# A change to a kernel

A Trainium2 kernel in raw Bass. Each change is traced through the code before it is run; then its result is given, and at the end why.

## The inputs

From the reference program:

~~~python
kernel_name = 'mk_flamingo_gated_d4_seqx_r8_f7ed8c'
~~~

The reference program's inputs, by name, type and shape:

~~~text
x: float32 [4, 256, 128]
ctx_1024: float32 [4, 256, 128]
_lenS2: int32 [4]
mask_BxS_bf1: bool [4, 256]
mask_Bx1xSxS2_if1: int32 [4, 1, 256, 256]
g_xattn: float32 [4]
g_ffn: float32 [4]
L0_xattn_Wq: float32 [128, 128]
L0_ffn_Wr: float32 [8, 128]
L0_ffn_W1: float32 [8, 128, 512]
L0_ffn_b1: float32 [8, 512]
L0_ffn_W2: float32 [8, 512, 128]
L0_ffn_b2: float32 [8, 128]
L1_ffn_router_W: float32 [128, 15]
L1_ffn_router_b: float32 [15]
L1_ffn_sW1: float32 [128, 128]
L1_ffn_sb1: float32 [128]
L1_ffn_sW2: float32 [128, 128]
L1_ffn_sb2: float32 [128]
L1_ffn_eW1: float32 [15, 128, 128]
L1_ffn_eb1: float32 [15, 128]
L1_ffn_eW2: float32 [15, 128, 128]
L1_ffn_eb2: float32 [15, 128]
L2_xattn_attn_norm_w: float32 [2, 128]
L2_xattn_Wq: float32 [2, 128, 1024]
L2_xattn_Wk: float32 [2, 128, 1024]
L2_xattn_Wv: float32 [2, 128, 1024]
L2_xattn_Wo: float32 [2, 1024, 128]
L2_xattn_bo: float32 [2, 128]
L2_xattn_cross_norm_w: float32 [2, 128]
L2_xattn_cWq: float32 [2, 128, 1024]
L2_xattn_cWk: float32 [2, 128, 1024]
L2_xattn_cWv: float32 [2, 128, 1024]
L2_xattn_cWo: float32 [2, 1024, 128]
L2_xattn_cbo: float32 [2, 128]
L2_xattn_ff_norm_w: float32 [2, 128]
L2_xattn_ff_w1: float32 [2, 128, 512]
L2_xattn_ff_b1: float32 [2, 512]
L2_xattn_ff_w2: float32 [2, 512, 128]
L2_xattn_ff_b2: float32 [2, 128]
L2_xattn_norm_out_w: float32 [128]
L2_xattn_proj_w: float32 [128, 128]
L2_xattn_proj_b: float32 [128]
L2_ffn_weight: float32 [128, 128]
L3_xattn_Wq: float32 [128, 128]
L3_xattn_bq: float32 [128]
L3_xattn_Wk: float32 [128, 128]
L3_xattn_bk: float32 [128]
L3_xattn_Wv: float32 [128, 128]
L3_xattn_bv: float32 [128]
L3_xattn_Wo: float32 [128, 128]
L3_xattn_bo: float32 [128]
L3_ffn_router_w: float32 [8, 128]
L3_ffn_rg: float32 [8, 128, 512]
L3_ffn_ru: float32 [8, 128, 512]
L3_ffn_rd: float32 [8, 512, 128]
L3_ffn_sg: float32 [128, 1024]
L3_ffn_su: float32 [128, 1024]
L3_ffn_sd: float32 [1024, 128]
~~~

## The kernel

This version passes the check below. Parts that the changes do not touch are left out, as marked.

~~~python
from contextlib import ExitStack
import concourse.bass as bass
from concourse import mybir
from concourse.alu_op_type import AluOpType as ALU
F32 = mybir.dt.float32
F32R = mybir.dt.float32r
BF16 = mybir.dt.bfloat16
I32 = mybir.dt.int32
U8 = mybir.dt.uint8
ACT = mybir.ActivationFunctionType
AX = mybir.AxisListType
P = 128
B, S, D = 4, 256, 128
HALVES = 2
NB = B // HALVES
QT = S // P
NT = NB * QT
TOK = NT * P
TILES = B * S // P
HEADS = 16
DK = D // HEADS
PAD = 32
GN = D * PAD // DK // P
DH = 64
INNER = HEADS * DH
FT = INNER // P
ROT = 32
FF = 512
E1, K1 = 15, 3
E3, K3 = 8, 2
CAP = int(1.25 * B * S / E3)
HIGH_BITS = -4096
LOWEST = -3.0e38
MASKED = -1.0e30
NORM_LAG, TURN_LAG, MIX_LAG, OUT_LAG = 2, 3, 5, 6
NS, NTB = 3, 3
FILL = 3
TAIL_FILL = 10
RING = {1: 4, 2: 6, 4: 8}
SEMS = 24
class Core:
    def __init__(self):
        self.stage = 0
    def semaphores(self, nc, names):
        self.stage += 1
        before = self.sems[(self.stage + 1) % 2]
        nc.gpsimd.sem_clear(range(before[0].num, before[-1].num + 1))
        return self.sems[self.stage % 2][:len(names)]
def allocate(nc, ctx):
    c = Core()
    c.constants = nc.alloc_semaphore("constants_loaded")
    c.attn_loaded = [nc.alloc_semaphore(f"attn_loaded_{j}") for j in range(2)]
    c.ff_loaded = nc.alloc_semaphore("ff_loaded")
    c.sems = [[nc.alloc_semaphore(f"set{j}_{i}") for i in range(SEMS)] for j in range(2)]
    def sb(name, shape, dt=F32):
        return ctx.enter_context(nc.sbuf_tensor(name, shape, dt))
    c.ident = sb("ident", [P, P])
    c.ident_bf = sb("ident_bf", [P, P], BF16)
    c.ones_bf = sb("ones_bf", [P, P], BF16)
    c.tri_bf = sb("tri_bf", [P, P], BF16)
    c.iota = sb("iota", [P, S])
    c.fill_bf = c.iota[:, :].bitcast(BF16)
    c.slot = sb("slot", [P, 2])
    c.rope = sb("rope", [P, QT, 2 * ROT])
    c.gate = sb("gate", [P, 8])
    c.x = sb("x_res", [P, NT, D])
    c.u = sb("u_res", [P, NT, D])
    c.y = sb("y_norm", [P, TILES, D])
    c.xT = sb("xT", [P, TOK])
    c.ctx = sb("ctx_tok", [P, NT, D])
    c.ctxT = sb("ctxT", [P, TOK])
    c.stats = sb("stats", [P, TILES, 6])
    c.mv = sb("mv", [P, TILES, 2])
    c.rstd = sb("rstd", [P, TILES])
    c.msq = sb("msq", [P, TILES])
    c.newton = sb("newton", [P, TILES])
    c.scaled = sb("scaled", [P, TILES])
    with nc.sbuf_tensor("qparts", [P, GN, TOK], F32R) as c.qparts, \
            nc.sbuf_tensor("kparts", [P, GN, TOK], F32R) as c.kparts:
        pass
    c.qT = sb("qT", [P, FT, TOK])
    with nc.sbuf_tensor("disp", [P, 2, TILES, CAP], F32R) as c.disp:
        pass
    c.kT = sb("kT", [P, FT, TOK])
    c.v = sb("v_tok", [P, NT, INNER])
    c.oT = sb("oT", [P, FT, TOK])
    c.roped = sb("roped", [P, 2, INNER])
    c.rot = sb("rot_tmp", [P, HEADS, ROT])
    c.probsT = sb("probsT", [P, 8, 2 * S])
    c.probs = c.roped[:, :, :].rearrange("p j (r t k) -> p (j r) t k", r=2, t=QT)
    c.whole, c.low = (c.roped[:, j, :].rearrange("p (i n) -> p i n", i=2) for j in range(2))
    c.parts = sb("parts", [P, 4])
    c.b3low = sb("b3low", [P, 2, GN])
    c.ones = sb("ones", [P, PAD])
    c.inv = c.rot[:, :, :].rearrange("p h r -> p (h r)")[:, 0:S]
    c.mx = sb("row_max", [P, 3, QT])
    c.nmx = sb("neg_max", [P, 3, QT])
    c.rsum = sb("row_sum", [P, 3, QT])
    c.rinv = sb("row_inv", [P, 3, QT])
    c.len_i = sb("len_i", [P, NB], I32)
    c.len_f = sb("len_f", [P, NB])
    c.mask_u8 = sb("mask_u8", [P, NB, S], U8)
    c.mask_i32 = sb("mask_i32", [P, NT, S], I32)
    c.m_len = sb("m_len", [P, NB, S])
    c.m_causal = sb("m_causal", [P, QT, S])
    c.pick = c.m_causal[0:E3, :, :].rearrange("p t k -> p (t k)").bitcast(BF16).rearrange("p (e n) -> p e n", e=E3)
    c.m_key = sb("m_key", [P, NB, S])
    c.m_full = c.mask_i32[:, :, :].bitcast(F32)
    c.raw = c.v[:, 0, :].rearrange("p (j n) -> p j n", n=P)
    c.rows = c.v[0:7 + E1 + 1 + 3 * FF // P, 1, 0:D]
    c.brows, c.bspread = c.v[0:3, 2, 0:D], c.v[0:3, 3, 0:GN * P]
    c.w0 = sb("w0_pad", [P, GN * P])
    c.w0r = sb("w0_rep", [P, GN * P])
    c.wr0 = sb("wr0", [P, 8])
    c.w1_0 = sb("w1_0", [P, FF])
    c.w2_0 = sb("w2_0", [P, FF // P, D])
    c.b2_0 = sb("b2_0", [P, D])
    c.wr1 = sb("wr1", [P, E1])
    c.br1 = sb("br1", [P, E1])
    c.ew1 = sb("ew1", [P, E1 + 1, D])
    c.ew2 = sb("ew2", [P, E1 + 1, D])
    c.eb2 = sb("eb2", [E1 + 1, D])
    c.wa = sb("w_attn", [P, 2, 4 * INNER])
    c.wff1 = sb("wff1", [P, FF])
    c.wff2 = sb("wff2", [P, FF // P, D])
    c.bff2 = sb("bff2", [P, D])
    c.bo2 = sb("bo2", [P, 4, D])
    cols = sb("columns", [P, 7 + E1 + 1 + 3 * FF // P])
    c.cols, at = cols, 0
    c.nw, at = cols[:, at:at + 7], at + 7
    c.eb1, at = cols[:, at:at + E1 + 1], at + E1 + 1
    c.b1_0, at = cols[:, at:at + FF // P], at + FF // P
    c.bff1 = cols[:, at:at + 2 * FF // P].rearrange("p (l f) -> p l f", l=2)
    c.proj = sb("proj", [P, D])
    c.projb = sb("projb", [P, D])
    c.signT = sb("signT", [P, D])
    c.neg = sb("neg", [P, D])
    c.w3 = sb("w3_pad", [P, 3, GN * P])
    c.b3 = sb("b3_pad", [P, 3, GN])
    c.wo3 = sb("wo3_pad", [P, GN, D])
    c.bo3 = sb("bo3", [P, D])
    c.lg = sb("logits", [P, TILES, 16])
    c.ex = sb("router_exp", [P, TILES, 16])
    c.rm = sb("router_max", [P, TILES])
    c.rs = sb("router_sum", [P, TILES])
    c.pr = sb("router_probs", [P, TILES, 16])
    c.top = sb("router_top", [P, TILES, 8])
    c.rest = sb("router_rest", [P, TILES, 16])
    c.sel = sb("router_sel", [P, TILES, 16])
    c.cw = sb("router_w", [P, TILES, 16])
    c.cwT = sb("router_wT", [16, TOK])
    c.acc = sb("acc", [P, NT, D])
    c.wr3 = sb("wr3", [P, E3])
    c.selb = sb("sel_bf", [P, TILES, E3], BF16)
    c.before = sb("sel_before", [P, TILES, E3], BF16)
    c.x3 = sb("x3", [P, TILES, D])
    c.ps = [ctx.enter_context(nc.psum_tensor(f"bank{i}", [P, 512], F32)) for i in range(8)]
    return c
class Chain:
    def __init__(self, eng, sem):
        self.eng, self.sem, self.n = eng, sem, 0
    def mark(self, ins):
        self.n += 1
        ins.then_inc(self.sem, 1)
    def link(self, ins):
        self.mark(ins)
        self.eng.wait_ge(self.sem, self.n)
def stage_setup(nc, c, A):
    n_rows = c.cols.shape[1]
    with ExitStack() as ctx:
        loaded, consts, wt, wt_free, turned, chain_v, chain_g = c.semaphores(nc, (
                "su_loaded", "su_consts", "su_transposed", "su_spread", "su_bank_free", "su_dve", "su_pool"))
        loads = [0]
        block = ctx.enter_context(nc.Block())
        @block.sync
        def _(sp):
            def load(dst, src):
                sp.dma_start(dst, src).then_inc(loaded, 16)
                loads[0] += 16
            raw = c.raw
            load(raw[:, 0, :], A["L0_xattn_Wq"])
            load(raw[:, 1, :], A["L3_xattn_Wq"])
            load(raw[:, 2, :], A["L3_xattn_Wk"])
            load(raw[:, 3, :], A["L3_xattn_Wv"])
            load(raw[:, 4, :], A["L3_xattn_Wo"])
            load(raw[:, 5, :], A["L2_ffn_weight"])
            load(raw[0:8, 6, :], A["L0_ffn_Wr"])
            load(raw[0:8, 7, :], A["L3_ffn_router_w"])
            load(c.gate[:, 0:4], A["g_xattn"].partition_broadcast(P))
            load(c.gate[:, 4:8], A["g_ffn"].partition_broadcast(P))
            load(c.parts[:, :], A["part_table"])
            for j, n in enumerate(("bq", "bk", "bv")):
                load(c.brows[j:j + 1, :], A["L3_xattn_" + n].rearrange("(a n) -> a n", a=1))
            at = 0
            for src in (A["L2_xattn_attn_norm_w"], A["L2_xattn_cross_norm_w"], A["L2_xattn_ff_norm_w"],
                        A["L2_xattn_norm_out_w"].rearrange("(a n) -> a n", a=1),
                        A["L1_ffn_eb1"], A["L1_ffn_sb1"].rearrange("(a n) -> a n", a=1),
                        A["L0_ffn_b1"][7].rearrange("(a n) -> a n", n=D),
                        A["L2_xattn_ff_b1"].rearrange("l (a n) -> (l a) n", n=D)):
                load(c.rows[at:at + src.shape[0], :], src)
                at += src.shape[0]
            sp.wait_ge(loaded, loads[0])
        @block.gpsimd
        def _(pool):
            g = Chain(pool, chain_g)
            g.mark(pool.memset(c.ident[:, :], 0.0))
            g.mark(pool.memset(c.ident_bf[:, :], 0.0))
            g.mark(pool.memset(c.tri_bf[:, :], 1.0))
            g.mark(pool.memset(c.m_causal[:, :, :], 0.0))
            g.mark(pool.memset(c.ones[:, :], 1.0))
            g.link(pool.memset(c.ones_bf[:, :], 1.0))
            for m in (c.ident, c.ident_bf):
                pool.affine_select(out=m[:, :], in_=m[:, :], compare_op=ALU.not_equal, fill=1.0, base=0,
                                   pattern=[[-1, P]], channel_multiplier=1).then_inc(consts, 1)
            pool.affine_select(out=c.tri_bf[:, :], in_=c.tri_bf[:, :], compare_op=ALU.is_ge, fill=0.0, base=0,
                               pattern=[[1, P]], channel_multiplier=-1)
            pool.affine_select(out=c.m_causal[:, :, :], in_=c.m_causal[:, :, :], compare_op=ALU.is_ge, fill=MASKED,
                               base=0, pattern=[[P, QT], [-1, S]], channel_multiplier=1)
            pool.iota(c.iota[:, :], pattern=[[1, S]], base=0, channel_multiplier=0,
                      allow_small_or_imprecise_dtypes=True)
            pool.iota(c.slot[:, :], pattern=[[P, 2]], base=0, channel_multiplier=1,
                      allow_small_or_imprecise_dtypes=True)
        @block.tensor
        def _(pe):
            pe.wait_ge(consts, 2)
            pe.wait_ge(loaded, loads[0])
            for j in range(8):
                n = P if j < 6 else 8
                pe.transpose(c.ps[j][:, 0:n], c.raw[0:n, j, :], c.ident[0:n, 0:n]).then_inc(wt, 1)
            pe.wait_ge(wt_free, 2)
            pe.wait_ge(turned, 1)
            for g in range(GN):
                pe.transpose(c.ps[4][:, g * P:(g + 1) * P], c.oT[:, 0, g * P:(g + 1) * P],
                             c.ident[:, :]).then_inc(wt, 1)
                pe.transpose(c.ps[5][:, g * 3:(g + 1) * 3], c.bspread[:, g * P:(g + 1) * P],
                             c.ident[0:3, 0:3]).then_inc(wt, 1)
            pe.transpose(c.ps[6][:, 0:n_rows], c.rows[:, :], c.ident[0:n_rows, 0:n_rows]).then_inc(wt, 1)
        @block.vector
        def _(dve):
# ... lines 240 to 244 left out
            def spread(dst, src):
                return dve.tensor_copy(dst.rearrange("p (h d) -> p h d", d=PAD)[:, :, 0:DK],
                                       src.rearrange("p (h d) -> p h d", d=DK))
# ... lines 248 to 275 left out
            def keep(dst, src):
                act.dma_start(dst, src).then_inc(c.constants, 16)
                later.append(dst)
# ... lines 279 to 304 left out
        def _(sp):
            def rows(a):
                return a.rearrange("b (t p) f -> p (b t) f", p=P)[:, bass.ds(half * NT, NT), :]
            sp.dma_start(c.x[:, :, :], rows(A["x"])).then_inc(loaded_x, 16)
            sp.dma_start(c.ctx[:, :, :], rows(A["ctx_1024"])).then_inc(loaded_ctx, 16)
            sp.dma_start(c.len_i[:, :], A["_lenS2"][bass.ds(half * NB, NB)].partition_broadcast(P)).then_inc(loaded, 16)
            sp.dma_start(c.mask_u8[:, :, :],
                         A["mask_BxS_bf1"][bass.ds(half * NB, NB), :].partition_broadcast(P)).then_inc(loaded, 16)
            sp.dma_start(c.mask_i32[:, :, :],
                         A["mask_Bx1xSxS2_if1"].rearrange("b a (t p) k -> p (b a t) k", p=P)[:, bass.ds(half * NT, NT), :]
                         ).then_inc(loaded, 16)
            sp.wait_ge(loaded, 48)
        @block.tensor
        def _(pe):
            pe.wait_ge(loaded_ctx, 16)
            for t in range(NT):
                pe.transpose(c.ps[0][:, t * P:(t + 1) * P], c.ctx[:, t, :], c.ident[:, :]).then_inc(tr, 1)
            pe.wait_ge(turned, 1)
            norm.pe(pe, c)
        @block.scalar
        def _(act):
            act.wait_ge(tr, NT)
            act.copy(c.ctxT[:, :], c.ps[0][:, :]).then_inc(turned, 1)
            norm.act(act, c)
# ... lines 329 to 342 left out
def rsqrt_steps(dve, v, c, n):
    ms, r, t, q = c.msq[:, 0:n], c.rstd[:, 0:n], c.newton[:, 0:n], c.scaled[:, 0:n]
    v.link(dve.tensor_scalar(r.bitcast(I32), ms.bitcast(I32), -0.5, float(0x5F1FFFF9), ALU.mult, ALU.add))
    v.link(dve.tensor_tensor(t, r, r, ALU.mult))
    v.link(dve.scalar_tensor_tensor(out=t, in0=t, scalar=-0.703952253, in1=ms, op0=ALU.mult, op1=ALU.mult))
    v.link(dve.scalar_tensor_tensor(out=r, in0=t, scalar=0.703952253 * 2.38924456, in1=r, op0=ALU.add, op1=ALU.mult))
    v.mark(dve.tensor_scalar(q, r, 0.375, None, ALU.mult))
    v.link(dve.tensor_tensor(t, r, r, ALU.mult))
    v.link(dve.tensor_tensor(t, t, ms, ALU.mult))
    v.link(dve.scalar_tensor_tensor(out=t, in0=t, scalar=-10.0 / 3.0, in1=t, op0=ALU.add, op1=ALU.mult))
    v.link(dve.scalar_tensor_tensor(out=r, in0=t, scalar=5.0, in1=q, op0=ALU.add, op1=ALU.mult))
# ... lines 354 to 378 left out
class Values:
    NAMES = ("va_done", "va_copied")
    def __init__(self, w, cols, loaded=None):
        self.w, self.loaded = w, loaded
        self.jobs = [(t, m * TOK) for t in range(NT) for m in range(cols // TOK)]
    def take(self, sems):
        self.done, self.copied = sems
    def pe(self, pe, c, first, last):
        if first == 0 and self.loaded:
            pe.wait_ge(*self.loaded)
        for i in range(first, last):
            t, m = self.jobs[i]
            if i >= 2:
                pe.wait_ge(self.copied, i - 1)
            pe.matmul(c.ps[4 + i % 2][:, :], c.ctxT[:, t * P:(t + 1) * P], self.w[:, m:m + TOK],
                      start=True, stop=True).then_inc(self.done, 1)
    def act(self, act, c, first, last):
        for i in range(first, last):
            t, m = self.jobs[i]
            act.wait_ge(self.done, i + 1)
            act.copy(c.v[:, t, m:m + TOK], c.ps[4 + i % 2][:, :]).then_inc(self.copied, 1)
class Norm:
    NAMES = ("nm_ready", "nm_inner", "nm_transposed") + Values.NAMES
    def __init__(self, src, kind, weight=None, inner=False, values=None):
        self.src, self.kind, self.weight, self.inner, self.values = src, kind, weight, inner, values
        self.early = len(values.jobs) * 3 // 4 if values else 0
    def take(self, sems):
        self.ready, self.ready_u, self.turned, *rest = sems
        if self.values:
            self.values.take(rest)
    def dve(self, dve, v, c):
        s = self.src
        if self.inner:
            norm_steps(dve, v, c, s, c.u, NT, "layer", self.ready_u, stats=False)
            dve.wait_ge(self.ready_u, NT)
            s = c.u
        norm_steps(dve, v, c, s, c.y, NT, self.kind, self.ready, stats=self.inner)
    def pe(self, pe, c):
        if self.values:
            self.values.pe(pe, c, 0, self.early)
        for t in range(NT):
            pe.wait_ge(self.ready, t + 1)
            pe.transpose(c.ps[6 + t // 2][:, (t % 2) * P:(t % 2 + 1) * P], c.y[:, t, :],
                         c.ident[:, :]).then_inc(self.turned, 1)
        if self.values:
            self.values.pe(pe, c, self.early, len(self.values.jobs))
    def act(self, act, c):
        if self.values:
            self.values.act(act, c, 0, self.early)
        for j in range(NT // 2):
            act.wait_ge(self.turned, 2 * j + 2)
            act.activation(c.xT[:, j * 2 * P:(j + 1) * 2 * P], c.ps[6 + j][:, 0:2 * P], ACT.Copy,
                           scale=1.0 if self.weight is None else self.weight)
        if self.values:
            self.values.act(act, c, self.early, len(self.values.jobs))
def residual_stats(dve, v, c, res, t, at):
    dve.wait_ge(v.sem, at)
    v.mark(dve.bn_stats(c.stats[:, t, :], res[:, t, :]))
def keep_clock(pe, c, bank, n):
    for _ in range(n):
        pe.matmul(bank[:, 0:S], c.ones_bf[:, :], c.fill_bf[:, 0:S], start=True, stop=True)
def background_loads(block, fetch, awaited):
    @block.sync
    def _(sp):
        for dst, src, sem in fetch:
            sp.dma_start(dst, src).then_inc(sem, 16)
        for sem, n in awaited:
            sp.wait_ge(sem, n)
def stage_narrow_qkv(nc, c, wq, wk, bias, fetch=(), awaited=()):
    with ExitStack() as ctx:
        done, freed, whole, low, high, joined = c.semaphores(nc, (
            "nq_done", "nq_freed", "nq_whole", "nq_low", "nq_high", "nq_joined"))
        block = ctx.enter_context(nc.Block())
        background_loads(block, fetch, awaited)
        jobs = [(c.kparts, wk, c.ctxT, 1, g) for g in range(GN)] + [(c.qparts, wq, c.xT, 0, g) for g in range(GN)]
        @block.tensor
        def _(pe):
            for i, (_, w, x, _, g) in enumerate(jobs):
                pe.matmul(c.ps[i][:, :], w[:, g * P:(g + 1) * P], x[:, :], start=True, stop=True).then_inc(done, 1)
            pe.wait_ge(freed, 1)
            keep_clock(pe, c, c.ps[0], TAIL_FILL)
        @block.scalar
        def _(act):
            for i, (dst, _, _, j, g) in enumerate(jobs):
                act.wait_ge(done, i + 1)
                if i >= 2:
                    act.wait_ge(joined, i - 1)
                b = 0.0 if bias is None else bias[:, j, g:g + 1]
                bl = 0.0 if bias is None else c.b3low[:, j, g:g + 1]
                act.activation(c.whole[:, i % 2, :], c.ps[i][:, :], ACT.Identity, bias=b).then_inc(whole, 1)
                act.activation(c.low[:, i % 2, :], c.ps[i][:, :], ACT.Identity, bias=bl,
                               scale=c.parts[:, 2 * j:2 * j + 1]).then_inc(freed, 1)
        @block.vector
        def _(dve):
            for i, (dst, _, _, j, g) in enumerate(jobs):
                dve.wait_ge(whole, i + 1)
                w = c.whole[:, i % 2, :].bitcast(I32)
                dve.tensor_scalar(w, w, HIGH_BITS, None, ALU.bitwise_and).then_inc(high, 1)
                dve.wait_ge(high, i + 1)
                dve.wait_ge(freed, i + 1)
                dve.scalar_tensor_tensor(out=dst[:, g, :], in0=c.whole[:, i % 2, :], scalar=c.parts[:, 2 * j + 1:2 * j + 2],
                                         in1=c.low[:, i % 2, :], op0=ALU.mult, op1=ALU.add).then_inc(joined, 1)
def stage_wide_qkv(nc, c, w, cross, fetch=()):
    kv = c.ctxT if cross else c.xT
    wq, wk, wv = (w[:, j * INNER:(j + 1) * INNER] for j in range(3))
    with ExitStack() as ctx:
        proj, passed, vdone, roped, rchain, tr, tfree = c.semaphores(nc, (
            "wq_proj", "wq_passed", "wq_vcopied", "wq_roped", "wq_dve", "wq_transposed", "wq_tfree"))
        block = ctx.enter_context(nc.Block())
        background_loads(block, fetch, ())
        units = [(j, t) for t in range(NT) for j in range(2)]
        n = len(units)
        @block.tensor
        def _(pe):
            for i in range(n + 1):
                if i < n:
                    j, t = units[i]
                    x = kv if j else c.xT
                    if i >= 2:
                        pe.wait_ge(roped, i - 1)
                        pe.wait_ge(passed, i - 1)
                    for m in range(2):
                        mm = pe.matmul(c.ps[2 * (i % 2) + m][:, :], x[:, t * P:(t + 1) * P],
                                       (wk if j else wq)[:, m * 512:(m + 1) * 512], start=True, stop=True)
                    mm.then_inc(proj, 1)
                    if j and not cross:
                        if t:
                            pe.wait_ge(vdone, t)
                        for m in range(2):
                            mm = pe.matmul(c.ps[6 + m][:, :], kv[:, t * P:(t + 1) * P], wv[:, m * 512:(m + 1) * 512],
                                           start=True, stop=True)
                        mm.then_inc(proj, 1)
                if i >= 1:
                    k = i - 1
                    pe.wait_ge(roped, k + 1)
                    pe.wait_ge(passed, k + 1)
                    for m in range(2):
                        if 2 * k + m >= 2:
                            pe.wait_ge(tfree, 2 * k + m - 1)
                        for f in range(4):
                            mm = pe.transpose(c.ps[4 + m][:, f * P:(f + 1) * P],
                                              c.roped[:, k % 2, (4 * m + f) * P:(4 * m + f + 1) * P], c.ident[:, :])
                        mm.then_inc(tr, 1)
            keep_clock(pe, c, c.ps[0], TAIL_FILL)
        @block.scalar
        def _(act):
            def transposed_out(k):
                j, t = units[k]
                for m in range(2):
                    act.wait_ge(tr, 2 * k + m + 1)
                    act.copy((c.kT if j else c.qT)[:, 4 * m:4 * m + 4, t * P:(t + 1) * P],
                             c.ps[4 + m][:, :].rearrange("p (f n) -> p f n", f=4)).then_inc(tfree, 1)
            for i in range(n + 1):
                if i < n:
                    j, t = units[i]
                    act.wait_ge(proj, i + 1 if cross else i + t + 1)
                    if i >= 2:
                        act.wait_ge(tr, 2 * i - 2)
                    for m in range(2):
                        act.wait_ge(rchain, 6 * i + 3 * (m + 1))
                        cp = act.copy(c.roped[:, i % 2, m * 512:(m + 1) * 512]
                                      .rearrange("p (h d) -> p h d", d=DH)[:, :, ROT:DH],
                                      c.ps[2 * (i % 2) + m][:, :].rearrange("p (h d) -> p h d", d=DH)[:, :, ROT:DH])
                    cp.then_inc(passed, 1)
                    if j and not cross:
                        act.wait_ge(proj, i + t + 2)
                        for m in range(2):
                            cp = act.copy(c.v[:, t, m * 512:(m + 1) * 512], c.ps[6 + m][:, :])
                        cp.then_inc(vdone, 1)
                if i >= 1:
                    transposed_out(i - 1)
        @block.vector
        def _(dve):
            v = Chain(dve, rchain)
            half = ROT // 2
            for i, (j, t) in enumerate(units):
                dve.wait_ge(proj, i + 1 if cross else i + t + 1)
                if i >= 2:
                    dve.wait_ge(tr, 2 * i - 2)
                if i >= 1:
                    dve.wait_ge(roped, i)
                cos = c.rope[:, t % QT, 0:ROT]
                sin = c.rope[:, t % QT, ROT:2 * ROT]
                def over_heads(a):
                    return a.rearrange("p (h d) -> p h d", h=1).to_broadcast([P, HEADS // 2, a.shape[-1]])
                for m in range(2):
                    src = c.ps[2 * (i % 2) + m][:, :].rearrange("p (h d) -> p h d", d=DH)
                    dst = c.roped[:, i % 2, m * 512:(m + 1) * 512].rearrange("p (h d) -> p h d", d=DH)
                    tmp = c.rot[:, m * 8:(m + 1) * 8, :]
                    v.mark(dve.tensor_tensor(dst[:, :, 0:ROT], src[:, :, 0:ROT], over_heads(cos), ALU.mult))
                    v.mark(dve.tensor_tensor(tmp[:, :, 0:half], src[:, :, half:ROT], over_heads(sin[:, 0:half]),
                                             ALU.mult))
                    v.mark(dve.tensor_tensor(tmp[:, :, half:ROT], src[:, :, 0:half], over_heads(sin[:, half:ROT]),
                                             ALU.mult))
                dve.wait_ge(v.sem, v.n)
                full = c.roped[:, i % 2, :].rearrange("p (h d) -> p h d", d=DH)[:, :, 0:ROT]
                dve.tensor_tensor(full, full, c.rot[:, :, :], ALU.add).then_inc(roped, 1)
def stage_heads(nc, c, units, per_group, scale, out_bias=None, late=False):
    n = len(units)
    split = per_group // 2
    ring = RING[per_group]
    with ExitStack() as ctx:
        scored, mchain, biased, exped, inverted, normed, turned, copied, mixed, out_free = c.semaphores(nc, (
            "hd_scored", "hd_max", "hd_negmax", "hd_exp", "hd_inverted", "hd_normed", "hd_turned", "hd_copied",
            "hd_mixed", "hd_outfree"))
        block = ctx.enter_context(nc.Block())
        scores = [c.ps[i] for i in range(NS)]
        turns = [c.ps[NS + i] for i in range(NTB)]
        outs = [c.ps[6 + i] for i in range(2)]
        @block.tensor
        def _(pe):
            for i in range(n + MIX_LAG + split):
                if i < n:
                    q, k, _, _, _, _ = units[i]
                    if i >= NS:
                        pe.wait_ge(exped, 2 * (i - NS + 1))
                    for t in range(QT):
                        mm = pe.matmul(scores[i % NS][:, t * S:(t + 1) * S], q(t), k, start=True, stop=True)
                    mm.then_inc(scored, 1)
                if i < TURN_LAG:
                    keep_clock(pe, c, outs[1], FILL)
                if 0 <= i - TURN_LAG < n:
                    j = i - TURN_LAG
                    pe.wait_ge(exped if late else normed, QT * (j + 1))
                    if j >= NTB:
                        pe.wait_ge(copied, j - NTB + 1)
                    for kt in range(QT):
                        for t in range(QT):
                            mm = pe.transpose(turns[j % NTB][:, kt * S + t * P:kt * S + (t + 1) * P],
                                              c.probs[:, j % 4, t, kt * P:(kt + 1) * P], c.ident[:, :])
                    mm.then_inc(turned, 1)
                for step in range(2):
                    j = i - MIX_LAG - step * split
                    if j < 0 or j >= n or j % per_group != per_group - 1:
                        continue
                    g = j // per_group
                    if step == 0:
                        pe.wait_ge(copied, j + 1)
                        if g >= 2:
                            pe.wait_ge(out_free, g - 1)
                    at = slice(S, 2 * S) if late and step else slice(0, S)
                    for kt in range(QT) if late else (step,):
                        for u in range(g * per_group, (g + 1) * per_group):
                            _, _, v, rows, _, _ = units[u]
                            mm = pe.matmul(outs[g % 2][rows, at], c.ones[:, :] if late and step else v(kt),
                                           c.probsT[:, u % ring, kt * S:(kt + 1) * S],
                                           start=(kt == 0), stop=(kt == QT - 1))
                    if step:
                        mm.then_inc(mixed, 1)
        @block.vector
        def _(dve):
            for i in range(n + OUT_LAG + split + (per_group - 1 if late else 0)):
                if i < n:
                    mask = units[i][4]
                    dve.wait_ge(scored, i + 1)
                    if i >= 3:
                        dve.wait_ge(exped, 2 * (i - 2))
                    if mask is None:
                        dve.tensor_reduce(c.mx[:, i % 3, :], scores[i % NS][:, :].rearrange("p (t k) -> p t k", t=QT),
                                          AX.X, ALU.max).then_inc(mchain, QT)
                    else:
                        for t in range(QT):
                            s = scores[i % NS][:, t * S:(t + 1) * S]
                            dve.tensor_tensor_reduce(s, s, mask(t), 1.0, LOWEST, ALU.add, ALU.max,
                                                     c.mx[:, i % 3, t:t + 1]).then_inc(mchain, 1)
                j = i - NORM_LAG
                if 0 <= j < n and not late:
                    dve.wait_ge(exped, 2 * (j + 1))
                    dve.reciprocal(c.rinv[:, j % 3, :], c.rsum[:, j % 3, :]).then_inc(inverted, 1)
                o = i - OUT_LAG - split - (per_group - 1)
                if late and o >= 0:
                    g, piece = o // per_group, o % per_group
                    at = slice(piece * S // per_group, (piece + 1) * S // per_group)
                    if piece == 0:
                        dve.wait_ge(mixed, g + 1)
                        if g:
                            dve.wait_ge(out_free, g)
                    dve.reciprocal(c.inv[:, at], outs[g % 2][:, S:2 * S][:, at]).then_inc(inverted, 1)
                if i < n:
                    dve.wait_ge(mchain, QT * (i + 1))
                    dve.tensor_scalar(c.nmx[:, i % 3, :], c.mx[:, i % 3, :], -scale, None, ALU.mult).then_inc(biased, 1)
                if 0 <= j < n and not late:
                    dve.wait_ge(inverted, j + 1)
                    for t in range(QT):
                        dve.tensor_scalar(c.probs[:, j % 4, t, :], c.probs[:, j % 4, t, :], c.rinv[:, j % 3, t:t + 1],
                                          None, ALU.mult).then_inc(normed, 1)
                j = i - OUT_LAG - split
                if late and o % per_group == per_group - 1 and o >= 0:
                    g, dst = o // per_group, units[o][5]
                    dve.wait_ge(inverted, o + 1)
                    dve.tensor_tensor(dst, outs[g % 2][:, 0:S], c.inv[:, :], ALU.mult).then_inc(out_free, 1)
                    if out_bias is not None:
                        dve.wait_ge(out_free, g + 1)
                        dve.tensor_scalar(dst, dst, out_bias(g), None, ALU.add)
                if not late and j >= 0 and j % per_group == per_group - 1:
                    g = j // per_group
                    dve.wait_ge(mixed, g + 1)
                    dve.tensor_copy(units[j][5], outs[g % 2][:, 0:S]).then_inc(out_free, 1)
        @block.scalar
        def _(act):
            for i in range(n + TURN_LAG):
                if i < n:
                    act.wait_ge(biased, i + 1)
                    if i >= 4:
                        act.wait_ge(turned, i - 3)
                    if i >= 3 and not late:
                        act.wait_ge(inverted, i - 2)
                    for t in range(QT):
                        act.activation(c.probs[:, i % 4, t, :], scores[i % NS][:, t * S:(t + 1) * S], ACT.Exp,
                                       bias=c.nmx[:, i % 3, t:t + 1], scale=scale,
                                       accum_out=None if late else c.rsum[:, i % 3, t:t + 1]).then_inc(exped, 1)
                j = i - TURN_LAG
                if j >= 0:
                    act.wait_ge(turned, j + 1)
                    if j >= ring:
                        act.wait_ge(mixed, (j - ring) // per_group + 1)
                    act.copy(c.probsT[:, j % ring, :], turns[j % NTB][:, :]).then_inc(copied, 1)
def narrow_units(c, mask):
    def unit(b, h):
        g, r = h // 4, PAD * (h % 4)
        return (lambda t: c.qparts[r:r + PAD, g, (b * QT + t) * P:(b * QT + t + 1) * P],
                c.kparts[r:r + PAD, g, b * S:(b + 1) * S],
                lambda kt: c.v[:, b * QT + kt, g * P + r:g * P + r + PAD],
                slice(r, r + PAD), lambda t: mask(b, t), c.oT[:, g, b * S:(b + 1) * S])
    return [unit(b, h) for b in range(NB) for h in range(HEADS)]
def wide_units(c, mask):
    def unit(b, h):
        g, r = h // 2, DH * (h % 2)
        return (lambda t: c.qT[r:r + DH, g, (b * QT + t) * P:(b * QT + t + 1) * P],
                c.kT[r:r + DH, g, b * S:(b + 1) * S],
                lambda kt: c.v[:, b * QT + kt, h * DH:(h + 1) * DH],
                slice(r, r + DH), mask and (lambda t: mask(b, t)), c.oT[:, g, b * S:(b + 1) * S])
    return [unit(b, h) for b in range(NB) for h in range(HEADS)]
def single_units(c):
    def unit(b):
        return (lambda t: c.xT[:, (b * QT + t) * P:(b * QT + t + 1) * P], c.ctxT[:, b * S:(b + 1) * S],
                lambda kt: c.ctx[:, b * QT + kt, :], slice(0, P), lambda t: c.m_causal[:, t, :],
                c.oT[:, 0, b * S:(b + 1) * S])
    return [unit(b) for b in range(NB)]
def stage_turn_back(nc, c, groups, width, gate, norm):
    with ExitStack() as ctx:
        tr, chain_v, *nsems = c.semaphores(nc, ("tb_turned", "tb_dve") + Norm.NAMES)
        norm.take(nsems)
        block = ctx.enter_context(nc.Block())
        @block.tensor
        def _(pe):
            for t in range(NT):
                for g in range(groups):
                    mm = pe.transpose(c.ps[t][:, g * P:(g + 1) * P], c.oT[:, g, t * P:(t + 1) * P], c.ident[:, :])
                mm.then_inc(tr, 1)
            norm.pe(pe, c)
        @block.scalar
        def _(act):
            norm.act(act, c)
        @block.vector
        def _(dve):
            v = Chain(dve, chain_v)
            for t in range(NT):
                dve.wait_ge(tr, t + 1)
                src = c.ps[t][:, 0:groups * P]
                dst = c.x[:, t, :]
                if width < P:
                    src = src.rearrange("p (h d) -> p h d", d=PAD)[:, :, 0:width]
                    dst = dst.rearrange("p (h d) -> p h d", d=width)
                v.mark(dve.scalar_tensor_tensor(out=dst, in0=src, scalar=gate, in1=dst, op0=ALU.mult, op1=ALU.add))
            for t in range(NT):
                residual_stats(dve, v, c, c.x, t, t + 1)
            norm.dve(dve, v, c)
def stage_out(nc, c, w, tiles, res, bias, gate, norm=None, fetch=(), awaited=(), keep=None):
    with ExitStack() as ctx:
        done, chain_v, *nsems = c.semaphores(nc, ("op_done", "op_dve") + Norm.NAMES)
        block = ctx.enter_context(nc.Block())
        background_loads(block, fetch, awaited)
        if norm:
            norm.take(nsems)
        @block.tensor
        def _(pe):
            for t in range(NT):
                for f in range(tiles):
                    mm = pe.matmul(c.ps[t][:, 0:D], c.oT[:, f, t * P:(t + 1) * P], w[:, f, :],
                                   start=(f == 0), stop=(f == tiles - 1))
                mm.then_inc(done, 1)
            if norm:
                norm.pe(pe, c)
        @block.scalar
        def _(act):
            if norm:
                norm.act(act, c)
        @block.vector
        def _(dve):
            v = Chain(dve, chain_v)
            add_residual(dve, v, c, done, res, bias, gate, norm)
            if keep is not None:
                dve.wait_ge(v.sem, v.n)
                dve.tensor_copy(keep, res[:, :, :])
def add_residual(dve, v, c, done, res, bias, gate, norm):
    for t in range(NT):
        dve.wait_ge(done, t + 1)
        if bias is None:
            v.mark(dve.scalar_tensor_tensor(out=res[:, t, :], in0=c.ps[t][:, 0:D], scalar=gate(t), in1=res[:, t, :],
                                            op0=ALU.mult, op1=ALU.add))
# ... lines 780 to 818 left out
        def _(act):
            for f in range(nf):
                act.wait_ge(up, f + 1)
                act.activation(c.qT[:, f, :], c.ps[4 + f][:, :], ACT.Gelu, bias=b1[:, f:f + 1]).then_inc(act_done, 1)
            if routed:
                act.wait_ge(centred, 1)
                act.activation(c.ex[:, 0:NT, 0:e], c.lg[:, 0:NT, 0:e], ACT.Exp).then_inc(exped, 1)
            norm.act(act, c)
        @block.vector
        def _(dve):
            v = Chain(dve, chain_v)
            if routed:
                dve.wait_ge(logits, 1)
                v.link(dve.tensor_copy(c.lg[:, 0:NT, 0:e],
                                       c.ps[0][:, 0:16 * NT].rearrange("p (t e) -> p t e", e=16)[:, :, 0:e]))
                softmax_steps(dve, v, c, NT, e, centred, exped)
                v.link(dve.tensor_scalar(c.cw[:, 0:NT, 0:1], c.pr[:, 0:NT, e - 1:e], c.gate[:, 4:5], None, ALU.mult))
            add_residual(dve, v, c, done, res, b2, gate, norm)
def softmax_steps(dve, v, c, n, e, logits_to, exped):
    lg, ex, pr = (a[:, 0:n, 0:e] for a in (c.lg, c.ex, c.pr))
    def wide(a):
        return a[:, 0:n].rearrange("p (n a) -> p n a", a=1).to_broadcast([P, n, e])
    v.link(dve.tensor_reduce(c.rm[:, 0:n], lg, AX.X, ALU.max))
    dve.tensor_tensor(lg, lg, wide(c.rm), ALU.subtract).then_inc(logits_to, 1)
    dve.wait_ge(exped, 1)
    v.link(dve.tensor_reduce(c.rs[:, 0:n], ex, AX.X, ALU.add))
    v.link(dve.reciprocal(c.rs[:, 0:n], c.rs[:, 0:n]))
    v.link(dve.tensor_tensor(pr, ex, wide(c.rs), ALU.mult))
def top_steps(dve, v, c, n, e, k):
    for t in range(n):
        v.mark(dve.max(c.top[:, t, :], c.pr[:, t, 0:e]))
    dve.wait_ge(v.sem, v.n)
    for j in range(k, 8):
        v.mark(dve.memset(c.top[:, 0:n, j:j + 1], -2.0))
    dve.wait_ge(v.sem, v.n)
    for t in range(n):
        v.mark(dve.match_replace(c.rest[:, t, 0:e], c.top[:, t, :], c.pr[:, t, 0:e], -1.0))
    dve.wait_ge(v.sem, v.n)
    v.link(dve.tensor_scalar(c.sel[:, 0:n, 0:e], c.rest[:, 0:n, 0:e], -1.0, None, ALU.is_equal))
# ... lines 858 to 871 left out
            def up_proj(e):
                if e >= 2:
                    pe.wait_ge(act_done, e - 1)
                pe.matmul(c.ps[2 + e % 2][:, :], c.ew1[:, e, :], c.xT[:, :], start=True, stop=True).then_inc(up, 1)
# ... lines 876 to 897 left out
        def _(act):
            act.wait_ge(centred, 1)
            act.activation(c.ex[:, 0:NT, 0:E1], c.lg[:, 0:NT, 0:E1], ACT.Exp).then_inc(exped, 1)
            for e in range(ne):
                act.wait_ge(up, e + 1)
                if e >= 2:
                    act.wait_ge(down, e - 1)
                act.activation(c.qT[:, e % 2, :], c.ps[2 + e % 2][:, :], ACT.Relu, bias=c.eb1[:, e:e + 1]).then_inc(act_done, 1)
            act.wait_ge(wt, 1)
            act.copy(c.cwT[:, :], c.ps[1][0:ne, :]).then_inc(wtc, 1)
            norm.act(act, c)
# ... lines 909 to 942 left out
        def _(pe):
            for t in range(NT):
                pe.matmul(c.ps[t][:, 0:D], c.xT[:, t * P:(t + 1) * P], w, start=True, stop=True).then_inc(done, 1)
            norm.pe(pe, c)
        @block.scalar
        def _(act):
            norm.act(act, c)
        @block.vector
        def _(dve):
            add_residual(dve, Chain(dve, chain_v), c, done, c.x, bias, lambda t: gate, norm)
SHARED = 2
def expert_weights(c, k):
    w = c.wa[:, k % 2, :]
    return w[:, 0:FF], w[:, FF:2 * FF], w[:, 2 * FF:3 * FF].rearrange("p (f n) -> p f n", n=D)
def expert_loads(c, A, k):
    if k < SHARED:
        a = k * FF
        srcs = (A["L3_ffn_sg"][:, a:a + FF], A["L3_ffn_su"][:, a:a + FF], A["L3_ffn_sd"][a:a + FF, :])
    else:
        srcs = (A["L3_ffn_rg"][k - SHARED], A["L3_ffn_ru"][k - SHARED], A["L3_ffn_rd"][k - SHARED])
    g, u, d = expert_weights(c, k)
    sem = c.attn_loaded[k % 2]
    return [(g, srcs[0], sem), (u, srcs[1], sem), (d, srcs[2].rearrange("(f p) n -> p f n", p=P), sem)]
def over_experts(a):
    return a[:, :].rearrange("p (n a) -> p n a", a=1).to_broadcast([P, TILES, E3])
def expert_slots(dve, c, e):
    place = last_buffers(c)[2]
    for t in range(TILES):
        last = dve.tensor_scalar(c.disp[:, e % 2, t, :], c.iota[:, 0:CAP], place[:, t, e:e + 1], None, ALU.is_equal)
    return last
def last_buffers(c):
    return c.y, c.kT[:, 5:7, :], c.rest[:, :, 0:E3], c.cwT[0:E3, :].bitcast(BF16)
def stage_route3(nc, c, A):
# ... lines 976 to 980 left out
    with ExitStack() as ctx:
# ... lines 982 to 988 left out
        def _(sp):
            for k in range(SHARED + 1):
                if k == SHARED:
                    sp.wait_ge(down, 2)
                for dst, src, sem in expert_loads(c, A, k):
                    sp.dma_start(dst, src).then_inc(sem, 16)
        @block.tensor
        def _(pe):
            def up_proj(first, last):
                for n in range(first, last):
                    k, s = steps[n // nf]
                    f = n % nf
                    g, u, _ = expert_weights(c, k)
                    if n % (2 * nf) == 0:
                        pe.wait_ge(c.attn_loaded[k], 48)
                    if n >= 2:
                        pe.wait_ge(hsem, n - 1)
                    x = xallT[:, s, :]
                    pe.matmul(c.ps[n % 2][:, :], g[:, f * P:(f + 1) * P], x, start=True, stop=True).then_inc(gsem, 1)
                    pe.matmul(c.ps[2 + n % 2][:, :], u[:, f * P:(f + 1) * P], x, start=True, stop=True).then_inc(usem, 1)
            def down_proj(i):
                k, _ = steps[i]
                pe.wait_ge(hsem, nf * (i + 1))
                if i >= 2:
                    pe.wait_ge(used, NT * (i - 1))
                for t in range(NT):
                    for f in range(nf):
                        mm = pe.matmul(c.ps[4 + i % 2][:, t * P:(t + 1) * P],
                                       hidden[:, (i % 2) * nf + f, t * P:(t + 1) * P],
                                       expert_weights(c, k)[2][:, f, :], start=(f == 0), stop=(f == nf - 1))
                mm.then_inc(down, 1)
# ... lines 1020 to 1054 left out
        def _(act):
            def gates(first, last):
                for n in range(first, last):
                    act.wait_ge(gsem, n + 1)
                    if n >= 2:
                        act.wait_ge(hsem, n - 1)
                    act.activation(c.probsT[:, n % 2, :], c.ps[n % 2][:, :], ACT.Silu).then_inc(silu, 1)
            for j in range(2):
                act.wait_ge(xturned, j + 1)
# ... lines 1064 to 1077 left out
        def _(dve):
            v = Chain(dve, chain_v)
            def gated(first, last):
                for n in range(first, last):
                    i = n // nf
                    dve.wait_ge(silu, n + 1)
                    dve.wait_ge(usem, n + 1)
                    if i >= 2:
                        dve.wait_ge(down, i - 1)
                    dve.tensor_tensor(hidden[:, (i % 2) * nf + n % nf, :], c.ps[2 + n % 2][:, :], c.probsT[:, n % 2, :],
                                      ALU.mult).then_inc(hsem, 1)
            def add(i):
                dve.wait_ge(down, i + 1)
                if i >= 2:
                    dve.wait_ge(used, NT * (i - 1))
                for t in range(NT):
                    x = c.x3[:, steps[i][1] * NT + t, :]
                    dve.scalar_tensor_tensor(out=x, in0=c.ps[4 + i % 2][:, t * P:(t + 1) * P],
                                             scalar=c.gate[:, 7:8], in1=x, op0=ALU.mult, op1=ALU.add).then_inc(used, 1)
# ... lines 1097 to 1141 left out
def stage_experts3(nc, c, A, out):
    nf = FF // P
    placeT = last_buffers(c)[3]
    xparts = c.qparts[:, :, :].rearrange("p (j s) (t n) -> p j (s t) n", j=2, n=D)
    spread0, spread1 = (c.probsT[0:r, j:j + 2, :].rearrange("p s n -> p (s n)") for r, j in ((P, 0), (CAP - P, 2)))
    placeb, y = c.probsT[:, 6:8, :], c.acc
    tiles = ((0, P), (P, CAP))
    with ExitStack() as ctx:
# ... lines 1150 to 1155 left out
        def _(sp):
            for e in range(1, E3):
                if e >= 2:
                    sp.wait_ge(down, e - 1)
                for dst, src, sem in expert_loads(c, A, SHARED + e):
                    sp.dma_start(dst, src).then_inc(sem, 16)
            rows = out.rearrange("b (t p) f -> p (b t) f", p=P)
            for s in range(2):
                sp.wait_ge(added, TILES * (E3 - 1) + NT * (s + 1))
                sp.dma_start(rows[:, s * NT:(s + 1) * NT, :], c.x3[:, s * NT:(s + 1) * NT, :]).then_inc(stored, 16)
            sp.wait_ge(stored, 32)
        @block.tensor
        def _(pe):
            def place_rows(e):
                if e:
                    pe.wait_ge(pcopied, e)
                for j in range(2):
                    mm = pe.matmul(c.ps[3 + j][:, :], c.pick[:, e, :], placeT[:, j * TOK:(j + 1) * TOK],
                                   start=True, stop=True)
                mm.then_inc(placed, 1)
            def gather(e):
                if e >= 2:
                    pe.wait_ge(picked, e - 1)
                if e:
                    pe.wait_ge(gcopied, e)
                for t in range(TILES):
                    for j in range(2):
                        mm = pe.matmul(c.ps[2][:, 0:CAP], xparts[:, j, t, :], c.disp[:, e % 2, t, :],
                                       start=(t == 0 and j == 0), stop=(t == TILES - 1 and j == 1))
                mm.then_inc(gathered, 1)
# ... lines 1186 to 1224 left out
        def _(act):
            def gathered_out(e):
                act.wait_ge(gathered, e + 1)
                if e:
                    act.wait_ge(up, nf * e)
                act.copy(c.xT[:, 0:CAP], c.ps[2][:, 0:CAP]).then_inc(gcopied, 1)
            def gates(e):
                for f in range(nf):
                    n = e * nf + f
                    act.wait_ge(up, n + 1)
                    if n >= 2:
                        act.wait_ge(hsem, n - 1)
                    act.activation(c.probsT[:, 4 + n % 2, 0:CAP], c.ps[n % 2][:, 0:CAP], ACT.Silu).then_inc(silu, 1)
            gathered_out(0)
            gates(0)
# ... lines 1240 to 1255 left out
        def _(dve):
            def gated(e):
                if e >= 2:
                    dve.wait_ge(down, e - 1)
                for f in range(nf):
                    n = e * nf + f
                    dve.wait_ge(silu, n + 1)
                    dve.tensor_tensor(c.oT[:, (e % 2) * nf + f, 0:CAP], c.ps[n % 2][:, S:S + CAP],
                                      c.probsT[:, 4 + n % 2, 0:CAP], ALU.mult).then_inc(hsem, 1)
            gated(0)
            for e in range(E3):
# ... lines 1267 to 1286 left out
def attention_loads(c, A, k):
    l, cross = k // 2, k % 2
    w, sem = c.wa[:, cross, :], c.attn_loaded[cross]
    names = ("cWq", "cWk", "cWv", "cWo") if cross else ("Wq", "Wk", "Wv", "Wo")
    parts = [A["L2_xattn_" + n][l] for n in names]
    return [(w[:, j * INNER:(j + 1) * INNER], parts[j], sem) for j in range(3)] + [
        (w[:, 3 * INNER:].rearrange("p (f n) -> p f n", n=D), parts[3].rearrange("(f p) n -> p f n", p=P), sem)]
def ff_loads(c, A, l):
    return [(c.wff1[:, :], A["L2_xattn_ff_w1"][l], c.ff_loaded),
            (c.wff2[:, :, :], A["L2_xattn_ff_w2"][l].rearrange("(f p) n -> p f n", p=P), c.ff_loaded),
            (c.bff2[:, :], A["L2_xattn_ff_b2"][l].partition_broadcast(P), c.ff_loaded)]
# ... lines 1298 to 1343 left out
def kernel(**inputs):
# ... lines 1345 to 1350 left out
    def give(name, a):
        a = np.ascontiguousarray(a)
        if a.dtype == np.bool_:
            a = a.view(np.uint8)
        arrays[f"in_{name}"] = a
        A[name] = nc.dram_tensor(f"in_{name}", a.shape, mb.dt.from_np(a.dtype), kind="ExternalInput").ap()
# ... lines 1357 to 1365 left out
    out = nc.dram_tensor("out_0", (B, S, D), F32, kind="ExternalOutput").ap()
# ... lines 1367 to 1370 left out
~~~

## The check

Each version is built for the chip and then run in the instruction-level simulator with its race detector on. The run must end, and the outputs must be finite and agree with the reference within bounds. A version can fail by a data race, a semaphore race, a deadlock, NaN or inf, wrong values, a read of memory that it has not written, or a refusal by the build. The simulator fills memory that was never written with NaN and refuses most reads of bytes that still belong to an earlier tile.

## Change 1, to the kernel above

~~~diff
--- before.py
+++ after.py
@@ -32,11 +32,10 @@
 HIGH_BITS = -4096
 LOWEST = -3.0e38
 MASKED = -1.0e30
-NORM_LAG, TURN_LAG, MIX_LAG, OUT_LAG = 2, 3, 5, 6
+NORM_LAG, TURN_LAG, MIX_LAG, OUT_LAG = 1, 3, 6, 7
 NS, NTB = 3, 3
 FILL = 3
-TAIL_FILL = 10
-RING = {1: 4, 2: 6, 4: 8}
+TAIL_FILL = 8
 SEMS = 24
 class Core:
     def __init__(self):
@@ -576,7 +575,7 @@
 def stage_heads(nc, c, units, per_group, scale, out_bias=None, late=False):
     n = len(units)
     split = per_group // 2
-    ring = RING[per_group]
+    ring = c.probsT.shape[1]
     with ExitStack() as ctx:
         scored, mchain, biased, exped, inverted, normed, turned, copied, mixed, out_free = c.semaphores(nc, (
             "hd_scored", "hd_max", "hd_negmax", "hd_exp", "hd_inverted", "hd_normed", "hd_turned", "hd_copied",
~~~

### Trace

1. Hunk 1: `NORM_LAG` 2→1, `MIX_LAG` 5→6 and `OUT_LAG` 6→7, with `TURN_LAG` staying 3. `TAIL_FILL` goes 10→8 and `RING` is deleted. This shifts DVE, PE and output trips in `stage_heads` and the dummy matmuls into `c.ps[0]`. Hunk 2: `ring = c.probsT.shape[1]`, so the ring behind the `probsT` slots and the `mixed` wait changes for per_group 1 and 2.

2. Does the new ring resolve? `probsT` is `[P, 8, 2 * S]`, so ring = 8. `.shape[1]` on a tensor is already used by `c.cols.shape[1]`. The old rings were 4, 6 and 8, so only groups of 1 and 2 grow. Slots 6 and 7 lie inside the tensor, which has its own allocation. The only printed use of `RING` is the replaced line; callers and other stages are partly left out.

3. Can a slot be overwritten early? ACT copies unit j into j % 8 after `act.wait_ge(mixed, (j - ring) // per_group + 1)`. Pair groups: j=8 waits mixed 1 (units 0, 1), j=9 mixed 1, j=10 mixed 2, j=31 mixed 12 (units 22, 23; slot 7 last held 23). Groups of 4: j=8..11 wait mixed 1, j=12 mixed 2. `mixed` rises on the last matmul of step 1. The Trainium skill, in "TensorE: Matmul & The Clock Gate", says matmuls complete in program order, so step 0 reads are covered. Single units have n=2 and never reuse a slot.

4. Does the later mix deadlock with groups of 4? Group g mixes at PE trip 4g+3+6+2 = 4g+11. Copy j=8 is in ACT trip 11 and needs PE trip 11's mix. Before that mix, PE trip 11 waits for exped 18 (exp 8), if not `late` for probs of unit 8 normed (DVE trip 9), and for copied 6 (copy 5, ACT trip 8). None needs copy 8. ACT trip 11 first needs biased 12, whose score is issued earlier in PE trip 11. Middle, g=3: copy 20 and mix both fall at trip 23, with copied 18 from ACT trip 20. No cycle.

5. Groups of 2: group g mixes at PE trip 2g+8. Copy j=2g+8 comes in ACT trip j+3, and the mix is at PE trip j, three earlier. This closes with room.

6. Does `NORM_LAG` 1 trap DVE? At trip i, DVE waits exped 2i, meaning exp i−1. That exp needs biased i, issued in DVE trip i−1; inverted i−3 (DVE trip i−3); and turned i−4, unit i−5 at PE trip i−2, whose norm is DVE trip i−4. At i=1, exp 0 needs only biased 1. At i=n, the last norm is j=n−1, inside the range. No wait points forward.

7. Are small buffers still protected? `rsum[i % 3]` is rewritten after inverted i−2, which covers reciprocal i−3. `nmx[i % 3]` is rewritten after exped 2(i−2), covering exp i−3. `rinv` is ordered by `wait_ge(inverted, j + 1)` before its readers. Unit j's `probs` slot is written by exp j, scaled after exped 2(j+1), turned after normed 2(j+1), and reused after turned i−3. Only the relative trip of the norm changed.

8. Do output banks collide? Non-late with 4: DVE copies g at trip 4g+12 after mixed g+1. PE step 0 of g+2 is at trip 4g+17 after out_free g+1. With 2: DVE is at 2g+9 and PE at 2g+11. Late with 4: out_free at DVE trip 4g+15, PE at 4g+17. Late with 2: out_free at DVE trip 2g+10, PE at 2g+11. That DVE trip asks for scored 2g+11, issued in PE trip 2g+10, so it can be met. Late piece 0 at 2g+9 needs out_free g, raised at DVE trip 2g+8.

9. Do accumulations overlap in a bank? Step 0 and step 1 of g are split trips apart (1 or 2), while step 0 of g+1 comes per_group later and in the other bank. `keep_clock(pe, c, outs[1], FILL)` ends at trip 2, before the first mix at 6.

10. Are the tails complete? Single: PE runs 8 trips, mixing at 6 and 7; DVE runs 9, copying at 7 and 8. Late: DVE range n+7+split+per_group−1 ends exactly at o = n−1. Every printed range uses the same constants.

11. `TAIL_FILL` 8: the matmuls into `ps[0]` follow `wait_ge(freed, 1)`, or the final roped and passed waits, and increment nothing. No count changes.

12. No fault was found. The riskiest access is ACT's overwrite of a `probsT` slot at the tightest lag (groups of 4), closed by the `mixed` wait with PE's mix free to run. The forecast is a pass; unseen code naming `RING` is the remaining risk.

Verdict before the run: it passes the check (chance of passing: 95 in 100).

### Result

The version passed the check.

## Why change 1 passed

A near version deadlocked:

~~~text
DeadlockException: Deadlock detected!
simulate(): machine quiescent with 59 timeline(s) still parked — deadlock:
  core 0 I-1637: parked on SemWait { wait: SyncWait { sync_type: semaphore, id: 133, ant_name: Some("set1_5"), wait_mode: sem_ge_imm, wait_value: Some(2), wait_reg: None }, receive_overhead_ns: 29 }
  core 0 I-1658: parked on SemWait { wait: SyncWait { sync_type: semaphore, id: 131, ant_name: Some("set1_3"), wait_mode: sem_ge_imm, wait_value: Some(2), wait_reg: None }, receive_overhead_ns: 7 }
[cut]
~~~

From that version to this one:

~~~diff
--- before.py
+++ after.py
@@ -33,9 +33,8 @@
 LOWEST = -3.0e38
 MASKED = -1.0e30
-NORM_LAG, TURN_LAG, MIX_LAG, OUT_LAG = 0, 3, 5, 6
+NORM_LAG, TURN_LAG, MIX_LAG, OUT_LAG = 1, 3, 6, 7
 NS, NTB = 3, 3
 FILL = 3
-TAIL_FILL = 10
-RING = {1: 4, 2: 6, 4: 8}
+TAIL_FILL = 8
 SEMS = 24
 class Core:
@@ -577,5 +576,5 @@
     n = len(units)
     split = per_group // 2
-    ring = RING[per_group]
+    ring = c.probsT.shape[1]
     with ExitStack() as ctx:
         scored, mchain, biased, exped, inverted, normed, turned, copied, mixed, out_free = c.semaphores(nc, (
~~~

The easiest place to break is `NORM_LAG` in the non-late path of `stage_heads`. In trip i, DVE runs `dve.wait_ge(exped, 2 * (j + 1))` with `j = i - NORM_LAG`, before it issues the `c.nmx` write that increments `biased`. ACT's exp of unit i first runs `act.wait_ge(biased, i + 1)`.

With lag 1, trip i waits for exp i−1, whose bias came from trip i−1. In trip 0, j is −1, so no wait on `exped` stands before `biased` reaches 1.

The near version had lag 0. Trip 0 then waits for exped 2, exp 0 waits for biased 1, and that increment stands behind DVE's wait. Counted in the order of the names, `set1_3` is `exped` and `set1_5` is `normed`. The value 2 on `exped` fits DVE's wait, and the value 2 on `normed` fits PE's `QT * (j + 1)` at j = 0. PE reaches that wait first only where n is below 4, so this is likely the `single_units` call. With more units, PE would stop earlier in trip 3 at `exped` 2. ACT's wait on `biased` is likely in the cut part.

The ordering rule comes from the code, and the message confirms the stop. The ring of 8 is kept safe by the `mixed` wait before each reuse.

On a chip. No chip run of this version is shown, and a pass in the simulator leaves that open.

The trace in hindsight. Step 6 decided it: DVE in trip i waits only for exp i−1, and at i=1 "exp 0 needs only biased 1". The near run shows that one trip less closes the cycle.

Step 9 is false in "split trips apart (1 or 2)": for per_group 1, `split` is 0 and both steps fall in the same trip. The accumulation stays in order there, so the conclusion holds.

The recounted trips of steps 3, 4, 5, 8 and 10 agree with the code. Step 12 named the `probsT` reuse as the riskiest access; the near run points to the norm lag, which step 6 had closed. The pass settles the doubt left in steps 2 and 12 about unseen uses of `RING`, as far as the simulated run reaches them.

To carry over. When a pipeline lag constant is lowered, check in the first trip that an engine's wait for another engine's result does not stand before the increment that this result needs.
